# A change to a kernel

A Trainium2 kernel in raw Bass. Each change is traced through the code before it is run; then its result is given, and at the end why.

## The inputs

The reference program's inputs, by name, type and shape:

~~~text
L0_attn_hidden_states: float32 [8, 256, 256]
L0_attn_Wi: float32 [256, 256]
L0_attn_Wf: float32 [256, 256]
L0_attn_Wg: float32 [256, 256]
L0_attn_g_norm_weight: float32 [256]
L0_attn_Wo: float32 [256, 256]
L0_ffn_gate_w: float32 [8, 256]
L0_ffn_router_bias: float32 [8]
L0_ffn_W1: float32 [8, 256, 176]
L0_ffn_W3: float32 [8, 256, 176]
L0_ffn_W2: float32 [8, 176, 256]
L0_ffn_sw1: float32 [352, 256]
L0_ffn_sw3: float32 [352, 256]
L0_ffn_sw2: float32 [256, 352]
L1_attn_Wq: float32 [256, 256]
L1_attn_bq: float32 [256]
L1_attn_Wk: float32 [256, 256]
L1_attn_bk: float32 [256]
L1_attn_Wv: float32 [256, 256]
L1_attn_bv: float32 [256]
L1_attn_Wo: float32 [256, 256]
L1_attn_bo: float32 [256]
L1_ffn_gate_w: float32 [256, 16]
L1_ffn_expert_bias: float32 [16]
L1_ffn_shared_gate_w: float32 [256, 128]
L1_ffn_shared_up_w: float32 [256, 128]
L1_ffn_shared_down_w: float32 [128, 256]
L1_ffn_experts_gate_up: float32 [16, 256, 256]
L1_ffn_experts_down: float32 [16, 128, 256]
~~~

## The kernel

This version passes the check below. Parts that the changes do not touch are left out, as marked.

~~~python
import numpy as np
import concourse.bass as bass
from concourse import mybir
from contextlib import ExitStack
F32 = mybir.dt.float32
F16 = mybir.dt.float16
I32 = mybir.dt.int32
U32 = mybir.dt.uint32
ALU = mybir.AluOpType
ACT = mybir.ActivationFunctionType
AX = mybir.AxisListType
P = 128
HALF = P // 2
D = 256
KD = D // P
# ... lines 16 to 20 left out
B, S = 8, 256
# ... lines 22 to 24 left out
GT = 4
NG = NTT // GT
# ... lines 27 to 55 left out
def macaron_kernel(nc, a, out):
    ctx = ExitStack()
    with ctx:
# ... lines 59 to 209 left out
        bank = [ctx.enter_context(nc.psum_tensor(f"bank{i}", [P, 512], F32)) for i in range(8)]
# ... lines 211 to 264 left out
        def stage(number, kind, prev):
            nd = BY_DVE[kind]
            copies = 2 * NG
            totals = dict(stats=NTT, aggr=NG, stdev=NG, rstd=NG, xn_dve=NG * nd, xn_act=NG * (GT - nd),
                          xT_psum=copies, xT=copies)
            mixes = kind in LAYERS
            if kind == "a":
                totals |= {k: len(UNITS) for k in ("aggr", "stdev", "rstd")}
# ... lines 273 to 275 left out
            if mixes:
# ... lines 277 to 281 left out
                if prev is None:
                    totals |= dict(ends=1, filled=16 * m.E)
                totals |= dict(dest=tiles // 4)
                totals |= {k: tiles for k in ("r_xT_psum", "r_xT", "r_up", "r_silu", "r_hid", "r_hT_psum",
                                              "r_hT", "r_down", "r_y")}
                if m.FIRST:
                    totals |= dict(first_listed=1, first_psum=1, first_starts=1, first_experts=1)
                lists = dict(rows_out=[16 * 2 * GT * (NG - 1), 16 * 2 * GT], row_in=[16 * rows_due(m, tiles - 1, q) for q in range(R)], y_out=[16 * turns(tiles, q) for q in range(R)],
                             y_in=[32] * (2 * NG))
            elif kind == "h":
                totals |= {k: KD * NG for k in ("f_psum", "i_psum", "g_psum", "keep", "in_", "si", "sq", "t1",
                                                "scan", "gw", "so", "t")}
                totals |= dict(ms_psum=NG, ms_rows=NG, ms_back=NG, ms=NG, rms=NG, o_psum=NTT)
            else:
                totals |= dict(q_psum=B, q=B * KD, k_psum=B, k=B * KD, v_psum=B, v=B, s_psum=B * KD,
                               f_psum=B * KD, fT=B * KD, o_psum=B, bo=B, exp=B * 2 * HEADS, pm=B * 2 * HEADS)
                totals |= {k: B * HEADS for k in ("mx", "nm", "ri", "pT_psum")}
                totals |= dict(pT0=B * KD, pT1=B * KD)
            got = {k: count(k, n) for k, n in totals.items()}
            got |= {k: [count(f"{k}{q}", n) for q, n in enumerate(each)] for k, each in lists.items()}
            got |= dict(kind=kind, prev=prev, mixes=mixes, nd=nd, x_new=count(f"x_new{number % 2}", NTT))
            return got
        stages, prev = [], None
        kinds = ["f0", "h", "f0", "f1", "a", "f1"]
        for number, kind in enumerate(kinds):
            prev = stage(number, kind, prev)
            stages.append(prev)
        for s, follows in zip(stages, stages[1:] + [None]):
            s["next"] = follows
        EARLY = 2
# ... lines 312 to 317 stand in the diff
        TRANSPOSED_AT = {0: 1, 2: 2, 3: 3}
        def ripe(b, c):
            h = 2 * b + c - 6
            return (h // 4, h % 4) if h >= 0 else (-1, 0)
        out_stored = sem("out_stored")
        def normalised(eng, s, g, t):
            nd = s["nd"]
            if t < nd:
                eng.wait_ge(*s["xn_dve"](nd * g + t + 1))
            else:
                eng.wait_ge(*s["xn_act"]((GT - nd) * g + t - nd + 1))
        HELD = {"f0": 2, "f1": 2}
        HELD_UP = {len(MOE0.KS): 11, len(MOE1.KS): 2}
        def down_bank(s, g, half):
            held = g - HELD[s["kind"]]
            if s["kind"] == "f1":
                return bank[((2, 4), (6, 7), (6, 7), (4, 5))[g][half]]
# ... lines 335 to 340 stand in the diff
            return bank[7]
        def first_bank(s):
            return bank[6][:, 0:2 * LAYERS[s["kind"]]["m"].FIRST]
        def known(j):
            return isinstance(j, int)
        def after(j, n):
            return not known(j) or j >= n
        def sequences(body):
            for b in range(B):
                body(b, b % 2)
        def before(b, c):
            return (b, c - 1) if c else (b - 1, KD - 1)
        block = ctx.enter_context(nc.Block())
        @block.sync
        def _(sp):
            x_dram = a["x"].rearrange("(g t p) d -> g p t d", g=NG, p=P)
            def load_x(g):
                sp.dma_start(X[:, g * GT:(g + 1) * GT, :], x_dram[g]).then_inc(x_in[g], 16)
            load_x(0)
            load_now(sp, "const")
            sp.wait_ge(zeros_set, 1)
            load_x(1)
            sp.wait_ge(routers_set, len(LAYERS))
            load_now(sp, "f0_router")
            load_now(sp, "f0_shared")
            load_x(2)
            load_x(3)
# ... lines 368 to 371 left out
            for n, s in enumerate(stages):
                if not s["mixes"]:
                    continue
                tiles = LAYERS[s["kind"]]["m"].TILES
                E = LAYERS[s["kind"]]["m"].E
                if s["prev"] is None:
# ... lines 378 to 392 left out
                def load_rows(j):
# ... lines 394 to 399 left out
                    if j == 0:
                        if s["prev"] is None:
# ... lines 402 to 429 left out
                if s["prev"] is None:
# ... lines 431 to 438 left out
            for u in range(2 * NG):
                sp.wait_ge(*last["x_new"](2 * (u + 1)))
# ... lines 441 to 443 left out
        def _(pool):
# ... lines 445 to 451 left out
            def in_turn(s, g, t):
                if early(s) and g == 0:
                    pool.wait_ge(*s["prev"]["s_psum"](12 + t))
# ... lines 455 to 461 left out
                elif t == 2:
                    if g in (1, 2) and not (early(s) and g == 2):
# ... lines 464 to 466 left out
            for n, s in enumerate(stages):
                if not s["mixes"]:
                    continue
                tiles = LAYERS[s["kind"]]["m"].TILES
# ... lines 471 to 485 left out
                follows = stages[n + 1] if n + 1 < len(stages) else None
                if follows and follows["kind"] == "a":
                    for b in range(B):
                        span = slice(BT * b, BT * (b + 1))
                        pool.wait_ge(*follows["xn_act"](BT * (b + 1)))
                        pool.wait_ge(*follows["exp"](2 * BT * (b + 4)))
                        pool.tensor_tensor(X[:, span, :], X[:, span, :], abo[:, :].unsqueeze(1).broadcast_to((P, BT, D)),
                                           ALU.add).then_inc(follows["bo"].sem, 1)
        @block.scalar
        def _(act):
            act.wait_ge(eps_set, 1)
            act.activation(unused[:, :], epsc[:, :], ACT.Sqrt)
            def stdev(s, g):
                act.wait_ge(*s["aggr"](g + 1))
                act.activation(sd[:, bass.ds(g * GT, GT)], mv[:, bass.ds(g * GT, GT), 1], ACT.Sqrt,
                               bias=epsc[:, :]).then_inc(s["stdev"].sem, 1)
            def normalise(s, g):
                act.wait_ge(*s["shift"](g + 1))
                for i in range(GT * g + s["nd"], GT * (g + 1)):
                    act.activation(XN[:, i, 0:D], X[:, i, :], ACT.Identity, scale=rs[:, i:i + 1],
                                   bias=shift[:, i:i + 1]).then_inc(s["xn_act"].sem, 1)
            def unit_stdev(s, n):
                first, end = UNITS[n]
                act.wait_ge(*s["aggr"](n + 1))
                act.activation(sd[:, first:end], mv[:, first:end, 1], ACT.Sqrt, bias=epsc[:, :]).then_inc(s["stdev"].sem, 1)
            def unit_normalise(s, n):
                act.wait_ge(*s["shift"](n + 1))
                for i in range(*UNITS[n]):
                    act.activation(XN[:, i, 0:D], X[:, i, :], ACT.Identity, scale=rs[:, i:i + 1],
                                   bias=shift[:, i:i + 1]).then_inc(s["xn_act"].sem, 1)
            def copy_pair(s, g, h, b):
                act.wait_ge(*s["xT_psum"](2 * g + h + 1))
                at = (GT * g + 2 * h) * P
                act.activation(XT[:, :, at:at + 2 * P], bank[b][:, :].rearrange("p (k n) -> p k n", k=KD),
                               ACT.Copy).then_inc(s["xT"].sem, 1)
            def copy_pairs(s, g, banks):
                copy_pair(s, g, 0, banks[0])
                copy_pair(s, g, 1, banks[1])
            def logits(s, g):
                act.wait_ge(*s["rl_psum"](g + 1))
                act.activation(lgT, logits_bank(s, g)[:, 0:P], ACT.Copy).then_inc(s["rl_copied"].sem, 1)
            def score(s, g):
                E = LAYERS[s["kind"]]["m"].E
                act.wait_ge(*s["lg_psum"](g + 1))
                act.activation(f_score[:, g * GT * E:(g + 1) * GT * E].rearrange("p (t e) -> p t e", e=E),
                               scores_bank(s, g)[:, 0:P].rearrange("p (t q) -> p t q", q=Q)[:, :, 0:E],
                               ACT.Sigmoid).then_inc(s["scored"].sem, 1)
            def mixture(s):
                L = LAYERS[s["kind"]]
                m = L["m"]
                nk = len(m.KS)
                def shared_silu(n):
                    kp = m.KS[n % nk]
                    act.wait_ge(*s["up"](n + 1))
# ... lines 540 to 550 stand in the diff
                        shared_silu(2 * g - 1)
                    if g == 0 and nk > 1:
                        stdev(s, g + 1)
                    logits(s, g)
                    if nk == 1 and not early(s):
                        score(s, g)
                    if g + 1 < NG and not (g == 0 and nk > 1):
                        stdev(s, g + 1)
                    if nk > 1 or early(s):
                        score(s, g)
                    if g + 1 < NG:
                        normalise(s, g + 1)
                    if nk == 1:
                        for n in beside_choice(g):
                            shared_silu(n)
                made_already = 2 * NG - 2 if nk > 1 else HELD_UP[nk]
                for n in range(made_already, HELD_UP[nk]):
                    shared_silu(n)
                def xT(j):
                    q = j % R
                    act.wait_ge(*s["r_xT_psum"](j + 1))
                    if j >= 2:
                        act.wait_ge(*s["r_up"](j - 1))
                    act.activation(xsT[q % 2], bank[q % 2][:, 0:D].rearrange("p (k n) -> p k n", k=KD),
                                   ACT.Copy).then_inc(s["r_xT"].sem, 1)
                def silu(j):
                    q = j % R
# ... lines 578 to 611 left out
            def recurrence(s):
# ... lines 613 to 625 left out
                def inputs(g):
                    for c in range(KD):
                        act.wait_ge(*s["i_psum"](KD * g + c + 1))
                        act.activation(g_si[c], gate_bank(g, 1, c)[:, :], ACT.Silu).then_inc(s["si"].sem, 1)
# ... lines 630 to 641 left out
                        act.wait_ge(*s["scan"](n + 1))
                        if g:
                            act.wait_ge(*s["t"](n - KD + 1))
                        act.activation(g_so[c], g_o[c], ACT.Silu).then_inc(s["so"].sem, 1)
                def mean_squares(g):
                    act.wait_ge(*s["ms_back"](g + 1))
                    act.activation(g_ms[:, GT * g:GT * (g + 1)], bank[1][:, P:2 * P].rearrange("p (t q) -> p t q", q=Q)[:, :, 0],
                                   ACT.Sqrt, scale=1.0 / D, bias=epsc[:, :]).then_inc(s["ms"].sem, 1)
                act.activation(unused[:, :], epsc[:, :], ACT.Sqrt)
                loaded(act, "h")
                stdev(s, 0)
                copy_pairs(s, 0, (0, 1))
                for g in range(NG):
                    forget(g)
                    if g == 0:
                        stdev(s, 1)
                    else:
                        squares(g - 1)
                    inputs(g)
                    if g + 1 < NG:
                        copy_pair(s, g + 1, 0, 0)
                    gate(g, 0)
                    if g + 1 < NG:
                        copy_pair(s, g + 1, 1, 0)
                    gate(g, 1)
                    output(g)
                    if g + 2 < NG:
# ... lines 669 to 676 stand in the diff
                    act.wait_ge(*s["q_psum"](b + 1))
                    for c in range(KD):
                        act.activation(qT[:, side, c, :], bank[1][:, c * S:(c + 1) * S], ACT.Identity,
                                       bias=abq[:, c:c + 1]).then_inc(s["q"].sem, 1)
                def keys(b, side):
                    act.wait_ge(*s["k_psum"](b + 1))
                    for c in range(KD):
                        act.activation(kT[:, side, c, :], bank[1][:, c * S:(c + 1) * S], ACT.Identity,
                                       bias=abk[:, c:c + 1]).then_inc(s["k"].sem, 1)
                def exps(b, c):
                    for h in range(2):
                        n = HEADS * b + 2 * c + h
                        act.wait_ge(*s["nm"](n + 1))
                        if after(b, 1) or c:
                            act.wait_ge(*s["pT_psum"](n - 1))
                        for q in range(BT):
                            act.activation(pm[h][:, q, :], bank[2 + h][:, q * S:(q + 1) * S], ACT.Exp,
                                           scale=SCORE_SCALE, bias=nm[h][:, q:q + 1],
                                           accum_out=sm[h][:, q:q + 1]).then_inc(s["exp"].sem, 1)
                def copy_pT(b, c):
                    act.wait_ge(*s["pT_psum"](HEADS * b + 2 * c + 1))
                    if after(b, 1) or c:
                        act.wait_ge(*s["f_psum"](KD * b + c))
                    act.activation(pT[0], bank[4][:, :].rearrange("p (k n) -> p k n", k=2),
                                   ACT.Copy).then_inc(s["pT0"].sem, 1)
                def features(b, c, side):
                    act.wait_ge(*s["f_psum"](KD * b + c + 1))
                    act.activation(fT[:, side, c, :], bank[6][:, c * S:(c + 1) * S], ACT.Copy).then_inc(s["fT"].sem, 1)
                def step(b, side):
                    for c in range(KD):
# ... lines 707 to 711 left out
                        if at == 3 and 0 <= g < EARLY:
                            logits(follows, g)
                        if b < B:
                            exps(b, c)
                        if b in TRANSPOSED_AT:
                            copy_pair(s, TRANSPOSED_AT[b], c, 0)
# ... lines 718 to 721 left out
                        if at == 2 and 0 <= g <= EARLY:
                            copy_pair(follows, g, 0, 0)
# ... lines 724 to 727 left out
                        if at == 0 and 0 <= g <= EARLY:
                            stdev(follows, g)
                        if at == 1 and 0 <= g <= EARLY:
                            normalise(follows, g)
                        if at == 2 and 0 <= g <= EARLY:
                            copy_pair(follows, g, 1, 1)
                        if at == 3 and 0 <= g < EARLY:
                            score(follows, g)
                unit_stdev(s, 0)
                unit_normalise(s, 0)
                copy_pair(s, 0, 0, 0)
# ... lines 739 to 743 left out
                copy_pair(s, 0, 1, 6)
# ... lines 745 to 757 left out
        def _(pe):
            loaded(pe, "const")
            def keep_busy(n, b):
                for _ in range(n):
                    pe.transpose(bank[b][:, 0:P], ident[:, :], ident[:, :])
            def transpose_pair(s, g, h, b):
                for t in (2 * h, 2 * h + 1):
                    normalised(pe, s, g, t)
                    for k in range(KD):
                        at = k * 2 * P + t % 2 * P
                        last = pe.transpose(bank[b][:, at:at + P], XN[:, GT * g + t, k * P:(k + 1) * P], ident[:, :])
                last.then_inc(s["xT_psum"].sem, 1)
            def transpose_pairs(s, g, banks):
                for h in range(2):
                    if g:
                        pe.wait_ge(*s["xT"](2 * (g - 1) + h + 1))
                    transpose_pair(s, g, h, banks[h])
            def logits(s, g):
                L = LAYERS[s["kind"]]
                pe.wait_ge(*s["xT"](2 * (g + 1)))
                for k in range(KD):
                    for t in range(GT):
                        last = pe.matmul(logits_bank(s, g)[t * Q:(t + 1) * Q, 0:P], L["router"][:, k, :],
                                         XT[:, k, (GT * g + t) * P:(GT * g + t + 1) * P],
                                         start=(k == 0), stop=(k == KD - 1))
                last.then_inc(s["rl_psum"].sem, 1)
            def placed(s, g):
                pe.wait_ge(*s["slotted"](g))
# ... lines 786 to 792 stand in the diff
                pe.transpose(scores_bank(s, g)[:, 0:P], lgT, ident[:, :]).then_inc(s["lg_psum"].sem, 1)
            def positions(s, g):
                E = LAYERS[s["kind"]]["m"].E
                pe.wait_ge(*s["both"](g + 1))
                pos = scores_bank(s, g)[:, P:P + (GT + 1) * E]
                marks = f_m16[:, g, 0:(GT + 1) * E]
                pe.matmul(pos, before16[:, :], marks, start=True, stop=False, skip_group_check=True)
                for i in range(GT):
                    n = GT - i
                    last = pe.matmul(pos[:, (i + 1) * E:].rearrange("p (t e) -> p t e", e=E), ones16[:, :],
                                     marks[:, i * E:(i + 1) * E].unsqueeze(1).broadcast_to((P, n, E)),
                                     start=False, stop=(i == GT - 1), skip_group_check=True)
                last.then_inc(s["pos_psum"].sem, 1)
            def mixture(s):
                L = LAYERS[s["kind"]]
                m = L["m"]
                E, nk = m.E, len(m.KS)
                def shared_up(n):
                    g, c = n // nk, n % nk
                    kp = m.KS[c]
                    if n >= 2:
                        pe.wait_ge(*s["hid"](n - 1))
                    for w, b in ((L["s1"], 2), (L["s3"], 4)):
                        for k in range(KD):
                            last = pe.matmul(bank[b + n % 2][0:kp, :], w[:, k, c * P:c * P + kp],
                                             XT[:, k, g * GW:(g + 1) * GW], start=(k == 0), stop=(k == KD - 1))
                    last.then_inc(s["up"].sem, 1)
                def shared_down(g):
                    pe.wait_ge(*s["hid"](nk * (g + 1)))
                    if nk == 1 and g == 1:
                        pe.wait_ge(*s["first_experts"](1))
                        placed(s, NG)
                    for h in range(2):
                        if g >= HELD[s["kind"]] + 2:
                            pe.wait_ge(*s["shared_added"](GT * (g - 2) + 2 * (h + 1)))
                        elif nk > 1 and 0 < g < HELD[s["kind"]]:
                            pe.wait_ge(*s["shared_added"](GT * (g - 1) + 2 * (h + 1)))
                        for t in (2 * h, 2 * h + 1):
                            for c, kp in enumerate(m.KS):
                                last = pe.matmul(down_bank(s, g, h)[:, t % 2 * D:(t % 2 + 1) * D],
                                                 f_HT[0:kp, (g * nk + c) % HTS, t * P:(t + 1) * P],
                                                 L["s2"][0:kp, c, :], start=(c == 0), stop=(c == nk - 1))
                            last.then_inc(s["down"].sem, 1)
                def tile_lists():
                    pe.wait_ge(*s["listed"](1))
                    placed(s, NG)
                    if nk == 1:
                        pe.wait_ge(*s["shared_added"](2 * GT))
                    last = pe.matmul(lists_bank(s)[:, 0:3 * HALF], ones[:, :], f_diag[:, :, :].rearrange("p c j -> p (c j)"),
                                     start=True, stop=True)
                    last.then_inc(s["list_psum"].sem, 1)
                def first_lists():
                    pe.wait_ge(*s["first_listed"](1))
# ... lines 846 to 852 stand in the diff
                        if g > 1:
                            positions(s, g - 1)
                    if g == 0:
                        loaded(pe, s["kind"] + "_router")
                    logits(s, g)
                    if g == 0:
                        if nk > 1:
                            logits_back(s, g)
                        loaded(pe, s["kind"] + "_shared")
                        if s["prev"] is not None and s["prev"]["mixes"]:
                            pe.wait_ge(*s["prev"]["shared_added"](NTT))
                    if nk > 1:
                        shared_up(2 * g)
                    if nk > 1 and g == 0:
                        positions(s, g)
                    else:
                        logits_back(s, g)
                    if nk == 1:
                        for n in beside_choice(g):
                            shared_up(n)
                        if m.FIRST and g == NG - 1:
                            first_lists()
                        positions(s, g)
                if nk > 1:
                    shared_up(2 * NG - 1)
                    positions(s, NG - 1)
                    shared_up(2 * NG)
# ... lines 880 to 987 left out
            def recurrence(s):
                loaded(pe, "h")
                released = [s["in_"], s["in_"], s["si"], s["si"], s["gw"], s["gw"]]
# ... lines 991 to 1003 left out
                def project(g):
# ... lines 1005 to 1009 left out
                    else:
                        pe.wait_ge(*s["prev"]["shared_added"](NTT))
# ... lines 1012 to 1021 left out
                def squares(g):
                    pe.wait_ge(*s["sq"](KD * (g + 1)))
                    if g:
                        pe.wait_ge(*s["ms"](g))
                    for c in range(KD):
                        for t in range(GT):
                            last = pe.matmul(bank[1][t * Q:(t + 1) * Q, 0:P], ones[:, 0:Q], g_sq[:, g % 2, c, t * P:(t + 1) * P],
                                             start=(c == 0), stop=(c == KD - 1))
                    last.then_inc(s["ms_psum"].sem, 1)
                def squares_back(g):
                    pe.wait_ge(*s["ms_rows"](g + 1))
                    pe.transpose(bank[1][:, P:2 * P], g_rows, ident[:, :]).then_inc(s["ms_back"].sem, 1)
                def project_out(g):
                    pe.wait_ge(*s["t"](KD * (g + 1)))
                    for t in range(GT):
                        i = GT * g + t
                        if i >= 2:
                            pe.wait_ge(*s["x_new"](i - 1))
                        for c in range(KD):
                            last = pe.matmul(bank[6 + t % 2][:, 0:D], g_t[:, g % 2, c, t * P:(t + 1) * P], hw["wo"][:, c, :],
                                             start=(c == 0), stop=(c == KD - 1))
                        last.then_inc(s["o_psum"].sem, 1)
                transpose_pair(s, 0, 0, 0)
                transpose_pair(s, 0, 1, 1)
                for g in range(NG):
                    project(g)
                    if g >= 2:
                        project_out(g - 2)
# ... lines 1050 to 1057 stand in the diff
                def project(b, w, psum):
                    for c in range(KD):
                        for k in range(KD):
                            last = pe.matmul(bank[1][:, c * S:(c + 1) * S], aw[w][:, k, c * P:(c + 1) * P],
                                             XT[:, k, b * S:(b + 1) * S], start=(k == 0), stop=(k == KD - 1))
                    last.then_inc(psum.sem, 1)
                def queries(b):
                    pe.wait_ge(*s["xT"](b + 1))
                    if after(b, 1):
                        pe.wait_ge(*s["k"](KD * b))
                    project(b, "wq", s["q_psum"])
                def keys(b):
                    pe.wait_ge(*s["q"](KD * (b + 1)))
                    g, at = ripe(b - 1, 1)
                    if at == 3 and 0 <= g < EARLY:
                        pe.wait_ge(*follows["xT"](2 * (g + 1)))
                    project(b, "wk", s["k_psum"])
                def values(b, side):
                    pe.wait_ge(*s["xT"](b + 1))
                    if after(b, 1):
                        pe.wait_ge(*s["v"](b))
                    if after(b, 3):
                        pe.wait_ge(*s["x_new"](BT * (b - 2)))
                    for t in range(BT):
                        for k in range(KD):
                            last = pe.matmul(bank[7][:, t * D:(t + 1) * D], XT[:, k, (BT * b + t) * P:(BT * b + t + 1) * P],
                                             aw["wv"][:, k, :], start=(k == 0), stop=(k == KD - 1))
                    last.then_inc(s["v_psum"].sem, 1)
                def scores(b, c, side):
                    if c == 0:
                        pe.wait_ge(*s["k"](KD * (b + 1)))
                    if b == 0 and c == 0:
                        pe.wait_ge(*s["prev"]["shared_added"](NTT))
# ... lines 1091 to 1122 left out
                def project_out(b, side):
# ... lines 1124 to 1126 left out
                    else:
                        pe.wait_ge(*s["x_new"](BT * b))
# ... lines 1129 to 1132 left out
                    last.then_inc(s["o_psum"].sem, 1)
                def step(b, side):
                    for c in range(KD):
# ... lines 1136 to 1141 left out
                        if at == 3 and 0 <= g < EARLY:
                            logits(follows, g)
# ... lines 1144 to 1155 left out
                        if at == 1 and 0 < g <= EARLY:
                            positions(follows, g - 1)
                        if at == 2 and 0 <= g <= EARLY:
                            if g:
                                placed(follows, g)
                            else:
                                pe.wait_ge(*s["xT"](2 * NG))
                            transpose_pair(follows, g, 0, 0)
                        if back:
                            features(pb, pc, side if c else 1 - side)
                        if at == 2 and 0 <= g <= EARLY:
                            pe.wait_ge(*s["q"](KD * min(b + 2, B)))
                            pe.wait_ge(*s["k"](KD * (min(b, B - 1) + 1)))
                            transpose_pair(follows, g, 1, 1)
                        if at == 3 and 0 <= g < EARLY:
                            logits_back(follows, g)
                loaded(pe, follows["kind"] + "_router")
                keep_busy(20, 0)
                pe.wait_ge(*s["prev"]["shared_added"](GT * (NG - 1)))
# ... lines 1175 to 1189 left out
        def _(dve):
# ... lines 1191 to 1208 left out
            def combine(s, g):
                late = 0 if s is stages[-1] else 1
                if g == late and s["kind"] == "f0":
                    for held in range(max(HELD[s["kind"]], 0 if s["next"] and s["next"]["kind"] == "h" else NG - 1), NG):
# ... lines 1213 to 1216 left out
            def combine_pair(s, u):
# ... lines 1218 to 1221 left out
                for i in (2 * u, 2 * u + 1):
                    dve.wait_ge(*s["combined1"](i + 1))
                    dve.scalar_tensor_tensor(X[:, i, :], Y2[:, i, :], wts[:, 1, i:i + 1], X[:, i, :],
                                             ALU.mult, ALU.add).then_inc(s["x_new"].sem, 1)
            def taken(s, g):
                if s["prev"] is None:
                    dve.wait_ge(x_in[g], 16)
                else:
                    if s["prev"]["mixes"]:
                        combine(s["prev"], g)
                    dve.wait_ge(*s["prev"]["x_new"](GT * (g + 1)))
# ... lines 1233 to 1235 left out
            def moments(s, g):
                statistics(s, GT * g, GT * (g + 1))
                aggregate(s, g)
# ... lines 1239 to 1249 left out
            def unit_scales(s, n):
                span = slice(*UNITS[n])
                dve.wait_ge(*s["stdev"](n + 1))
# ... lines 1253 to 1256 left out
            def scales(s, g):
                span = slice(GT * g, GT * (g + 1))
                dve.wait_ge(*s["stdev"](g + 1))
                dve.reciprocal(rs[:, span], sd[:, span]).then_inc(s["rstd"].sem, 1)
                dve.wait_ge(*s["rstd"](g + 1))
                dve.scalar_tensor_tensor(shift[:, span], mv[:, span, 0], -1.0, rs[:, span],
                                         ALU.mult, ALU.mult).then_inc(s["shift"].sem, 1)
            def normalise(s, g):
                for i in range(GT * g, GT * g + s["nd"]):
                    dve.tensor_scalar(XN[:, i, 0:D], X[:, i, :], mv[:, i, 0:1], rs[:, i:i + 1],
                                      ALU.subtract, ALU.mult).then_inc(s["xn_dve"].sem, 1)
            def scale_all(s, g):
                span = slice(GT * g, GT * (g + 1))
                dve.wait_ge(*s["stdev"](g + 1))
                dve.reciprocal(rs[:, span], sd[:, span]).then_inc(s["rstd"].sem, 1)
                dve.wait_ge(*s["rstd"](g + 1))
                normalise(s, g)
            def routing(s):
# ... lines 1275 to 1314 left out
                                          ALU.add).then_inc(s["both"].sem, 1)
# ... lines 1316 to 1357 left out
                def tile_lists():
                    if s["prev"] is None:
# ... lines 1360 to 1436 left out
                    chain(dve.reciprocal(f_sum, f_sum))
                    chain(dve.scalar_tensor_tensor(wts[:, :, :], tall, 0.5, f_sum.unsqueeze(1).broadcast_to((P, 2, NTT)),
                                                   ALU.mult, ALU.mult))
                def shared_hidden(first, end):
                    for n in range(first, end):
                        g, c = n // nk, n % nk
                        kp = m.KS[c]
                        dve.wait_ge(*s["silu"](n + 1))
                        if n >= HTS:
                            dve.wait_ge(*s["down"](GT * ((n - HTS) // nk + 1)))
                        dve.tensor_tensor(f_HT[0:kp, n % HTS, :], f_sg[n % 2][0:kp, :], bank[4 + n % 2][0:kp, :],
                                          ALU.mult).then_inc(s["hid"].sem, 1)
                return dict(steps=steps, choose=choose, place=place, tile_lists=tile_lists, copy_lists=copy_lists,
                            weights=weights, lanes=lanes, dest=dest, shared_hidden=shared_hidden, limits=limits, first_lists=first_lists,
                            copy_first=copy_first)
            ahead = {}
            def mixture(s):
                L = LAYERS[s["kind"]]
                m = L["m"]
                nk, NT = len(m.KS), m.TILES
                r = ahead["routing"] if early(s) else routing(s)
                steps, choose, place, tile_lists, copy_lists = (r[k] for k in ("steps", "choose", "place", "tile_lists", "copy_lists"))
                weights, lanes, dest, shared_hidden = (r[k] for k in ("weights", "lanes", "dest", "shared_hidden"))
                limits, first_lists, copy_first = r["limits"], r["first_lists"], r["copy_first"]
                def arrive(g):
                    taken(s, g)
                    moments(s, g)
# ... lines 1464 to 1470 stand in the diff
                    finish(0)
                if nk > 1:
                    for g in range(NG):
                        if g:
                            choose(g - 1)
                        if g + 1 < NG:
                            arrive(g + 1)
                        if g == 1:
                            place(g - 1)
                        if g:
                            shared_hidden(2 * g - 2, 2 * g)
                        if g > 1:
                            place(g - 1)
                        if g + 1 < NG:
                            finish(g + 1)
                    choose(NG - 1)
                    shared_hidden(2 * NG - 2, 2 * NG)
                else:
                    for g in range(EARLY if early(s) else 0, NG):
                        if g + 1 < NG:
                            arrive(g + 1)
                            if early(s):
                                finish(g + 1)
                        choose(g)
                        if g + 1 < NG and not early(s):
                            finish(g + 1)
                        if g == NG - 1:
# ... lines 1498 to 1561 left out
                if s["kind"] == "f1":
                    for g in range(HELD["f1"], NG if s["next"] is None else NG - 1):
                        shared_add(s, g)
                elif s["next"]["kind"] != "h":
# ... lines 1566 to 1568 left out
            def recurrence(s):
                def front(g):
                    for c in range(KD):
                        n = KD * g + c
                        dve.wait_ge(*s["si"](n + 1))
                        dve.tensor_tensor(g_t1[c], g_si[c], g_in[c], ALU.mult).then_inc(s["t1"].sem, 1)
                        dve.wait_ge(*s["t1"](n + 1))
                        for b in range(GW // S):
                            seq = slice(b * S, (b + 1) * S)
                            last = dve.tensor_tensor_scan(g_o[c][:, seq], g_keep[c][:, seq], g_t1[c][:, seq], 0.0,
                                                          ALU.mult, ALU.add)
                        last.then_inc(s["scan"].sem, 1)
                def back(g):
                    for c in range(KD):
                        n = KD * g + c
                        dve.wait_ge(*s["so"](n + 1))
                        dve.wait_ge(*s["gw"](n + 1))
                        if g >= 2:
                            dve.wait_ge(*s["o_psum"](GT * (g - 1)))
                        dve.tensor_tensor(g_t[:, g % 2, c, :], g_so[c], g_gw[c], ALU.mult).then_inc(s["t"].sem, 1)
                def output_scales(g):
                    span = slice(GT * g, GT * (g + 1))
                    dve.wait_ge(*s["ms"](g + 1))
                    dve.reciprocal(g_rms[:, span], g_ms[:, span]).then_inc(s["rms"].sem, 1)
                    dve.wait_ge(*s["rms"](g + 1))
                def add_out(s, g):
                    for i in range(GT * g, GT * (g + 1)):
                        dve.wait_ge(*s["o_psum"](i + 1))
                        dve.scalar_tensor_tensor(X[:, i, :], bank[6 + i % 2][:, 0:D], g_rms[:, i:i + 1], X[:, i, :],
                                                 ALU.mult, ALU.add).then_inc(s["x_new"].sem, 1)
                for g in range(2):
# ... lines 1600 to 1606 stand in the diff
                        moments(s, g + 2)
                    if g >= 2:
                        output_scales(g - 2)
                        add_out(s, g - 2)
# ... lines 1611 to 1619 stand in the diff
                r = ahead["routing"] = routing(follows)
                def values(b, side):
                    dve.wait_ge(*s["v_psum"](b + 1))
                    if after(b, 2):
                        dve.wait_ge(*s["f_psum"](KD * (b - 1)))
                    dve.tensor_tensor(vv[:, side], bank[7][:, :].rearrange("p (t d) -> p t d", t=BT),
                                      abv[:, :].unsqueeze(1).broadcast_to((P, BT, D)), ALU.add).then_inc(s["v"].sem, 1)
                def maxima(b, c):
                    dve.wait_ge(*s["s_psum"](KD * b + c + 1))
                    for h in range(2):
                        n = HEADS * b + 2 * c + h
                        dve.tensor_reduce(mx[h], bank[2 + h][:, :].rearrange("p (q n) -> p q n", q=BT),
                                          AX.X, ALU.max).then_inc(s["mx"].sem, 1)
                        dve.wait_ge(*s["mx"](n + 1))
                        dve.tensor_scalar(nm[h], mx[h], -SCORE_SCALE, None, ALU.mult).then_inc(s["nm"].sem, 1)
                def copy_pT(b, c):
                    dve.wait_ge(*s["pT_psum"](HEADS * b + 2 * c + 2))
                    if after(b, 1) or c:
                        dve.wait_ge(*s["f_psum"](KD * b + c))
                    dve.tensor_copy(pT[1], bank[5][:, :].rearrange("p (k n) -> p k n", k=2)).then_inc(s["pT1"].sem, 1)
                def weights(b, c):
                    for h in range(2):
                        n = HEADS * b + 2 * c + h
                        dve.wait_ge(*s["exp"](BT * (n + 1)))
                        dve.reciprocal(ri[h], sm[h]).then_inc(s["ri"].sem, 1)
                        dve.wait_ge(*s["ri"](n + 1))
                        for q in range(BT):
                            dve.tensor_scalar(pm[h][:, q, :], pm[h][:, q, :], ri[h][:, q:q + 1], None,
                                              ALU.mult).then_inc(s["pm"].sem, 1)
                def add_out(b):
                    dve.wait_ge(*s["o_psum"](b + 1))
                    dve.wait_ge(*s["bo"](b + 1))
                    for t in range(BT):
                        x = X[:, BT * b + t, :]
                        dve.tensor_tensor(x, bank[7][:, t * D:(t + 1) * D], x, ALU.add).then_inc(s["x_new"].sem, 1)
                def step(b, side):
                    for c in range(KD):
                        if b < B:
                            maxima(b, c)
                        if c == 0 and b >= 2:
                            add_out(b - 2)
# ... lines 1661 to 1664 left out
                        if c == 0 and b >= 3 and b % 2 and g <= EARLY:
                            dve.wait_ge(*s["x_new"](GT * (g + 1)))
                            statistics(follows, GT * g + 2, GT * (g + 1))
                            aggregate(follows, g)
                        elif c == 0 and b > 2 and g + 1 <= EARLY:
                            dve.wait_ge(*s["x_new"](GT * (g + 1) + 2))
                            statistics(follows, GT * (g + 1), GT * (g + 1) + 2)
                        if (b or c) and pb < B:
                            copy_pT(pb, pc)
                        if at == 0 and 0 < g <= EARLY:
                            r["choose"](g - 1, second=False)
                        if at == 1 and 0 <= g <= EARLY:
                            scales(follows, g)
# ... lines 1678 to 1681 left out
                        if c == 0 and b in (1, 2):
                            dve.wait_ge(*s["prev"]["x_new"](GT * (b + 2)))
                            statistics(s, *UNITS[b + 3])
                            unit(s, b + 3)
                            if b == 2:
                                dve.wait_ge(*s["x_new"](2))
                                statistics(follows, 0, 2)
                        if 2 * b + c < NG:
                            combine_pair(s["prev"], NG + 2 * b + c)
                        if at == 1 and 0 < g <= EARLY:
                            r["place"](g - 1)
                        if at == 0 and 0 < g <= EARLY:
                            r["choose"](g - 1, first=False)
                    if b == B:
                        add_out(b - 1)
                def arrive(n):
                    first, end = UNITS[n]
                    dve.wait_ge(*s["prev"]["shared_added"](GT * (first // GT + 1)))
                    combine_pair(s["prev"], n)
                    dve.wait_ge(*s["prev"]["x_new"](end))
# ... lines 1702 to 1705 left out
                shared_add(s["prev"], NG - 1)
# ... lines 1707 to 1712 left out
                dve.wait_ge(*s["prev"]["shared_added"](NTT))
# ... lines 1714 to 1780 left out
~~~

## The check

Each version is built for the chip and then run in the instruction-level simulator with its race detector on. The run must end, and the outputs must be finite and agree with the reference within bounds. A version can fail by a data race, a semaphore race, a deadlock, NaN or inf, wrong values, a read of memory that it has not written, or a refusal by the build. The simulator fills memory that was never written with NaN and refuses most reads of bytes that still belong to an earlier tile. The race detector takes semaphore waits and drains, with what follows from them, as order. Queue order serves between TensorE's matmuls and transposes, except in the row-tile case below; on another engine it does not order a compute instruction's write after an earlier compute instruction's read, whatever the distance. It also counts as data races, when nothing orders them, two engines on one PSUM bank and 32-partition quadrant, reads included; two matmuls from different row tiles of one tiling mode into one bank and quadrant; and two Pool instructions in which different Q7 cores both read or both write the same 16 partitions, the cores being counted from each operand's start partition. A wait on an engine's compute instruction covers its earlier compute instructions. Most reads of SBUF or PSUM bytes last written under another tensor's name are refused, padding included.

## Change 1, to the kernel above

~~~diff
--- before.py
+++ after.py
@@ -312,6 +312,8 @@
         def early(s):
             return s["prev"] is not None and s["prev"]["kind"] == "a"
         def logits_bank(s, g):
+            if begun(s) and g == 0:
+                return bank[5]
             return bank[0 if early(s) and g < EARLY else 6]
         def scores_bank(s, g):
             return bank[0][:, P:] if early(s) and g < EARLY else bank[7][:, :]
@@ -335,6 +337,8 @@
             return bank[(6, 7)[half] if held < 0 or held % 2 == 0 else (4, 5)[half]]
         def gate_bank(g, k, c):
             return bank[2 + (3 * KD * g + KD * k + c) % 4]
+        def begun(s):
+            return s["prev"] is not None and s["prev"]["kind"] == "h"
         def beside_choice(g):
             return range(max(g - 2, 0), max(g - 1, 0))
         def lists_bank(s):
@@ -540,11 +544,11 @@
                     if n >= 2:
                         act.wait_ge(*s["hid"](n - 1))
                     act.activation(f_sg[n % 2][0:kp, :], bank[2 + n % 2][0:kp, :], ACT.Silu).then_inc(s["silu"].sem, 1)
-                if not early(s):
+                if not early(s) and not begun(s):
                     stdev(s, 0)
                     normalise(s, 0)
                 for g in range(EARLY if early(s) else 0, NG):
-                    if not (early(s) and g == EARLY):
+                    if not (early(s) and g == EARLY) and not (begun(s) and g == 0):
                         copy_pairs(s, g, (0, 1))
                     if g and nk > 1:
                         shared_silu(2 * g - 2)
@@ -669,8 +673,13 @@
                         stdev(s, g + 2)
                     if g:
                         mean_squares(g - 1)
+                follows = s["next"]
+                stdev(follows, 0)
+                normalise(follows, 0)
                 squares(NG - 1)
                 mean_squares(NG - 1)
+                copy_pair(follows, 0, 0, 0)
+                copy_pair(follows, 0, 1, 3)
             def attention(s):
                 follows = s["next"]
                 def queries(b, side):
@@ -786,7 +795,7 @@
                 pe.wait_ge(*s["carried"](g))
             def logits_back(s, g):
                 pe.wait_ge(*s["rl_copied"](g + 1))
-                if early(s) and g == EARLY:
+                if early(s) and g == EARLY or begun(s) and g == 0:
                     pe.wait_ge(*s["prev"]["x_new"](NTT))
                 if g:
                     placed(s, g)
@@ -846,7 +855,7 @@
                     pe.matmul(first_bank(s), ones[:, :], f_diag1[:, :, 0:m.FIRST].rearrange("p c j -> p (c j)"),
                               start=True, stop=True, skip_group_check=True).then_inc(s["first_psum"].sem, 1)
                 for g in range(EARLY if early(s) else 0, NG):
-                    if not (early(s) and g == EARLY):
+                    if not (early(s) and g == EARLY) and not (begun(s) and g == 0):
                         transpose_pairs(s, g, (0, 1))
                     if g and nk > 1:
                         shared_up(2 * g - 1)
@@ -1050,8 +1059,10 @@
                 project_out(NG - 2)
                 squares(NG - 1)
                 squares_back(NG - 1)
+                transpose_pair(s["next"], 0, 0, 0)
+                pe.wait_ge(*s["si"](KD * NG))
+                transpose_pair(s["next"], 0, 1, 3)
                 project_out(NG - 1)
-                keep_busy(24, 0)
             def attention(s):
                 follows = s["next"]
                 loaded(pe, "a")
@@ -1464,7 +1475,7 @@
                 def finish(g):
                     scales(s, g)
                     normalise(s, g)
-                if not early(s):
+                if not early(s) and not begun(s):
                     arrive(0)
                     if s["prev"] is None:
                         constants()
@@ -1600,7 +1611,11 @@
                     taken(s, g)
                     moments(s, g)
                     scale_all(s, g)
+                follows = s["next"]
                 for g in range(NG):
+                    if g == NG - 1:
+                        dve.wait_ge(*s["x_new"](GT))
+                        moments(follows, 0)
                     front(g)
                     if g + 2 < NG:
                         taken(s, g + 2)
@@ -1611,9 +1626,12 @@
                     back(g)
                     if g + 2 < NG:
                         scale_all(s, g + 2)
-                for g in (NG - 2, NG - 1):
-                    output_scales(g)
-                    add_out(s, g)
+                scales(follows, 0)
+                output_scales(NG - 2)
+                add_out(s, NG - 2)
+                normalise(follows, 0)
+                output_scales(NG - 1)
+                add_out(s, NG - 1)
             def attention(s):
                 loaded(dve, "a")
                 follows = s["next"]
~~~

### Trace

1. The hunks, in order.
 - `logits_bank`: bank 5 instead of 6 for group 0 of a stage whose predecessor is `"h"`.
 - `begun(s)`: new predicate. With `kinds = f0,h,f0,f1,a,f1` it holds for stage 2 (f0) only.
 - Scalar `mixture`: skips `stdev(s,0)`, `normalise(s,0)` and the group 0 `copy_pairs` when begun.
 - Scalar `recurrence`: adds those steps for `follows`, copying from banks 0 and 3.
 - PE `logits_back`: waits on the predecessor's `x_new(NTT)` at g=0 when begun.
 - PE `mixture`: skips the group 0 transposes.
 - PE `recurrence`: transposes group 0 of the next stage into banks 0 and 3, with a wait on `si(KD*NG)`; drops `keep_busy(24, 0)`.
 - Vector `mixture`: skips `arrive(0)` and `finish(0)`.
 - Vector `recurrence`: adds `moments(follows, 0)`, `scales`, `normalise`.

2. Sizes: 16 tiles, GT=4, NG=4, KD=2. Do the moved increments balance the removed ones? The pieces removed for group 0 of stage 2 are 4 stats, 1 aggr, 1 stdev, 1 rstd, 1 shift, the XN writes, 2 `xT_psum` and 2 `xT`. Each is added once in `recurrence` with `follows` or `s["next"]`, on the same engine. Counts stay equal.

3. Could an h increment come after a moved one on a shared count? On Vector, h's last `moments` and `scale_all` (group 3) run in iteration g=1, while `moments(follows, 0)` runs at g=3 and `scales(follows, 0)` after the loop. On Scalar, the last `stdev(s, g + 2)` is at g=1 and the last h `copy_pair` (group 3) at g=2; the moved calls follow the loop. Each count is raised by one engine in program order, so a wait cannot be met by another stage's increment.

4. Is X[:, 0:4] final when its moments are taken? `add_out(s, 0)` runs at g=2, and `dve.wait_ge(*s["x_new"](GT))` asks for 4, which that call supplies. This matches the wait in `taken(s, g)` for a non-mixing predecessor. The h stage's earlier `taken` calls have already folded in stage 0. The data are final, and the read after write has a semaphore.

5. Vector queue order does not protect a later write from an earlier read, so mv, rs, shift and XN need a chain.
 - `mv[0:4]` and `rs[0:4]` were read by h's group 0 normalisation. PE's transposes waited for those through `normalised`. At g=2 Vector waited on `o_psum(1..4)`, which PE issued later. That orders the new writes.
 - sd[0:4]: Scalar waits on `aggr(1)` of follows, later on Vector than h's reciprocal.
 - `shift[0:4]` was last read in stage 0, before h's transposes of the same tiles.
 - XN[0:4] was last read by PE transposes, which come before `o_psum`. Scalar's share waits on `shift`, which carries Vector's knowledge.
 
 The hidden stats buffer was last read by an `aggr` that Scalar's `stdev` awaited, and Vector then awaited `stdev`.

6. Deadlock question, at the tail.
 - Vector: `back(3)`, `scales(follows,0)` (needs Scalar's `stdev`), `add_out(2)`, `normalise`, `add_out(3)`.
 - Scalar after `mean_squares(2)`: `stdev`, `normalise` (needs `shift`), `squares(3)`, `mean_squares(3)`, two copies.
 - PE: `project_out(2)`, `squares(3)`, `squares_back(3)`, transposes, `project_out(3)`.
 
 Scalar's `stdev` needs `aggr`, raised before `front(3)`. `shift` needs only `back(3)` and `stdev`. PE's `project_out(2)` waits on `x_new(7..10)`; Vector reaches those without any later PE step, each tile's output being consumed in turn. The transposes need `normalise`, which follows `add_out(2)`, already fed. `output_scales(3)` needs `ms(4)`, fed by `squares_back(3)`, which precedes the transposes. `project_out(3)` waits on `x_new(11..14)`, available in turn. No printed cycle; the writer of `ms_rows` is left out, but Vector's printed recurrence helpers do not contain it.

7. Bank 0: its last h reader is the group 3 copy. `project(3)` multiplies XT of group 3; its waits are partly left out. An independent line exists: PE waits on `si(8)` only before bank 3, but `squares(3)` waits on `sq(8)`, and Scalar's `squares(NG - 1)` runs after the g=2 copies if `sq` is raised there. More directly, Scalar's `xn_act` for follows also comes after those copies, if f0 leaves Scalar a tile. Either closes the read before the new write.

8. Bank 3: `2 + (6g + 2k + c) % 4` at g=3 gives k=0: banks 4,5; k=1: banks 2,3; k=2: banks 4,5. The last occupant of bank 3 is thus k=1, c=1, read by `ACT.Silu` raising `si(8)`. `pe.wait_ge(*s["si"](KD * NG))` is exactly that instruction. The Trainium skill counts same-bank accesses by two engines as a collision; this one is ordered.

9. Bank 5 for logits: the last use is the k=2, c=1 gate, whose release is named `gw`. `logits` waits on `xT(2)` of stage 2, after Scalar's gates. Scalar reads the logits through the same `logits_bank`. `shared_up(0)` takes banks 2 and 4; `shared_up(1)` takes 3 and 5 at g=1. By then PE has passed `rl_copied(1)` in `logits_back(s, 0)` and `xT(2)`, so both readers are finished. Writes go to four quadrants with `start=(k == 0)`, so groups do not clear each other's bits.

10. Banks 6, 7 and 1 afterwards: h's `add_out` reads 6 and 7. The transpose into bank 7 now waits for `x_new(16)`, and logits of g=1 into bank 6 follow it on PE. Bank 1 is rewritten by group 1's transpose after `wait_ge(xT(2))`, which Scalar raises after `mean_squares(3)`. The group 1 transpose into bank 0 waits on `xT(1)`.

11. XT[:, :, 0:512] is overwritten by Scalar after `xT_psum` of follows, which PE completes after `project(0)` read it; matmuls complete in program order per the Trainium skill. Both pairs fill all 512 columns before the copy. `keep_busy` carried no increment. All new operands match existing shapes and engines.

12. Weighing: no fault is found. The riskiest access is the transpose into bank 3 beside the last gates, closed by the `si(KD * NG)` wait; next is logits in bank 5, closed by `xT(2)` and `rl_copied(1)`. What remains is possible aliasing in the omitted allocation lines. The forecast is a pass.

Verdict before the run: it passes the check (chance of passing: 86 in 100).

### Result

The version passed the check.

## Why change 1 passed

A near version failed with a data race:

~~~text
PsumBankConflict: PSUM bank conflict (core 0): DVE READ(bank6) and the earlier PE WRITE(bank6) both use PSUM bank 6, partitions 0-31, and nothing orders them: the earlier instruction is PE instruction #666 and engine DVE is only synchronized with PE instructions through #659.
Prior Instruction I-6981 :  PE Matmult out=[dt.float32@bank6_set:[[512, 32], [1, 128]]] in=[dt.float32@XT_set+2048:[[4096, 128], [1, 128]], dt.float32@f0_router_set+32:[[64, 128], [1, 32]]] start_tensor_calc=False stop_tensor_calc=True tile_size=(128, 32) tile_position=(0, 0) 
[cut]
~~~

From that version to this one:

~~~diff
--- before.py
+++ after.py
@@ -313,4 +313,6 @@
             return s["prev"] is not None and s["prev"]["kind"] == "a"
         def logits_bank(s, g):
+            if begun(s) and g == 0:
+                return bank[5]
             return bank[0 if early(s) and g < EARLY else 6]
         def scores_bank(s, g):
@@ -794,5 +796,5 @@
             def logits_back(s, g):
                 pe.wait_ge(*s["rl_copied"](g + 1))
-                if early(s) and g == EARLY:
+                if early(s) and g == EARLY or begun(s) and g == 0:
                     pe.wait_ge(*s["prev"]["x_new"](NTT))
                 if g:
~~~

The easiest place to break is the first router output of stage 2, whose transposes and copies now end before `recurrence` finishes. PE reaches `logits` after `project_out(NG - 1)`, which waits only up to `x_new(14)`. Vector's `add_out(s, NG - 1)` still has to read tile 14 in bank 6 and tile 15 in bank 7.

The near version sent those logits to bank 6. Its message names PE's last router matmul for partitions 0-31 (`XT_set+2048`, k=1) and a DVE read of bank 6, with DVE synchronized only through #659 against #666. The reader is likely `add_out` on tile 14.

`return bank[5]` moves the write away. Bank 5 is free: its last gate raises `gw`, `back(3)` waits on `gw(8)` before raising `t(8)`, and `project_out(3)` waits on `t(8)`. For the next write, into bank 7, `begun(s) and g == 0` adds `x_new(NTT)`, which is 16, so tile 15 has been read. Bank 6 is next used by group 1's logits, behind that wait. Removing only one of the two edits was not run.

The deciding rule, one bank and quadrant on two engines needing order, is in the check and in the Trainium skill's PSUM page, which adds that the chip raises an error instead of stalling. The simulator pass itself settles nothing about the chip.

The trace in hindsight. The forecast was right. Steps 9 and 10 decided it: bank 5 is free, and bank 7 waits for `x_new(16)`. Recounted, one claim is false: step 7 says a tile left to Scalar closes bank 0, but `normalised` is awaited tile by tile, so `xn_act` precedes the first transpose only if tile 0 is Scalar's. Otherwise `xn_dve` of tile 0 closes it, since Vector's `scales(follows, 0)` waits on Scalar's `stdev(follows, 0)`, which comes after the g=2 copies. Step 9's "after Scalar's gates" rests on left-out lines for who raises `gw`; the printed `t(8)` wait in `project_out(3)` closes the bank without them. Step 7's other line depends on where `sq` is raised, which is left out. Step 5's stats buffer and step 6's `ms_rows` are also guesses about unprinted lines. The pass settles, for the simulator, the tail's possible cycle and the aliasing doubt of step 12.

To carry over. When a stage's opening work is moved into the previous stage's tail, compare the last semaphore value the producer has awaited with the last reader of each PSUM bank it writes next, and account for both the logits bank and the scores bank.
